# A change to a kernel

A Trainium2 kernel in raw Bass. Each change is traced through the code before it is run; then its result is given, and at the end why.

## The inputs

From the reference program:

~~~python
kernel_name = 'mk_seq_postln_d1_jaxref_r8_70a0e4'
~~~

The reference program's inputs, by name, type and shape:

~~~text
L0_attn_states: float32 [8, 256, 128]
L0_attn_Wq: float32 [128, 1024]
L0_attn_bq: float32 [1024]
L0_attn_Wk: float32 [128, 1024]
L0_attn_bk: float32 [1024]
L0_attn_Wv: float32 [128, 1024]
L0_attn_bv: float32 [1024]
L0_attn_Wo: float32 [1024, 128]
L0_attn_bo: float32 [128]
L0_ffn_centroids: float32 [8, 128]
L0_ffn_ln_g: float32 [8, 128]
L0_ffn_ln_b: float32 [8, 128]
L0_ffn_w1: float32 [8, 512, 128]
L0_ffn_b1: float32 [8, 512]
L0_ffn_w2: float32 [8, 128, 512]
L0_ffn_b2: float32 [8, 128]
~~~

## The kernel

This version passes the check below. Parts that the changes do not touch are left out, as marked.

~~~python
import math
from contextlib import ExitStack
import concourse.bass as bass
from concourse import mybir
from concourse.alu_op_type import AluOpType as ALU
ACT = mybir.ActivationFunctionType
AX = mybir.AxisListType
F32 = mybir.dt.float32
F32R = mybir.dt.float32r
BF16 = mybir.dt.bfloat16
F16 = mybir.dt.float16
I32 = mybir.dt.int32
U32 = mybir.dt.uint32
P = 128
EPS = 1e-5
BLOCK_TILES = 4
# ... lines 17 to 23 stand in the diff
VALUE_FACTOR = 4096.0
def value_units(k):
    if k < 0:
        return (0, 1)
    if k < 5:
        return ((2, 3), (4,), (5,), (6,), (7, 8))[k]
    return (k + 4,)
def bank_plan(groups):
    last = groups // 8 - 1
# ... lines 33 to 41 left out
def slot_plan(blocks):
    plan = {3: [("csum", 0, None)]}
    for b in range(blocks):
        for h in range(2):
            if b >= 1:
                plan.setdefault(8 * (b - 1) + 1 + h, []).append(("xT", b, h))
            plan.setdefault(8 * (b + 1) + 3 + h, []).append(("attn", b, h))
        plan.setdefault(8 * (b + 1) + 5, []).append(("aff", b, None))
# ... lines 50 to 56 stand in the diff
    E, F, _ = w1.shape
    N = B * S
    DH = 64
    C = HD // P
    BLOCKS = N // BLOCK
    FK = F // P
# ... lines 63 to 65 left out
    SLOTS = E * N + PAD_TILES * P
# ... lines 67 to 70 left out
    with ExitStack() as ctx:
        def sb(name, shape, dt=F32):
            return ctx.enter_context(nc.sbuf_tensor(name, shape, dt))
        def sem(name):
            return ctx.enter_context(nc.semaphore(name))
        ps_scores = ctx.enter_context(nc.psum_tensor("ps_scores", [P, 3, 512], F32))
        ps_ctx = ctx.enter_context(nc.psum_tensor("ps_ctx", [P, 2, 512], F32))
        ps_work = ctx.enter_context(nc.psum_tensor("ps_work", [P, WORK_BANKS, 512], F32))
        ps_proj = ctx.enter_context(nc.psum_tensor("ps_proj", [P, 512], F32))
        EX = BLOCK_TILES * DV
        beside = ps_ctx[:, :, EX:EX + P]
        beside_aff = ps_ctx[:, 0, EX + P:EX + P + BLOCK_TILES * E]
        beside_rank = ps_ctx[:, 1, EX + P:EX + P + BLOCK_TILES * E]
        ps_down = [ps_scores[:, 2, 0:D], ps_proj[:, 0:D]]
        ident = sb("ident", [P, P])
        before = sb("before", [P, P], BF16)
# ... lines 87 to 93 stand in the diff
        fill = sb("fill", [P, ROW])
        small_rows = sb("small_rows", [P, P])
        small = sb("small", [P, P])
        bv_parts = sb("bv_parts", [P, HD], F32R)
        b2_all = sb("b2_all", [P, E, D])
        x_all = sb("x_all", [P, N // P, D])
# ... lines 100 to 115 left out
        aT = sb("aT", [P, BLOCK])
        bv_row = sb("bv_row", [1, HD])
        y = sb("y", [P, BLOCK_TILES, D])
        stats = sb("stats", [P, BLOCK_TILES, 6])
        mv = sb("mv", [P, BLOCK_TILES, 2])
        squares = sb("squares", [P, 2, BLOCK_TILES, 1])
        roots = sb("roots", [P, 2, BLOCK_TILES, 1])
        rvar = sb("rvar", [P, BLOCK_TILES, 1])
# ... lines 124 to 139 stand in the diff
        seen = sb("seen", [P, E], BF16)
        block_sum = sb("block_sum", [P, E, 1])
        slot8 = sb("slot8", [P, BLOCK_TILES, E])
        slot8c = sb("slot8c", [P, BLOCK_TILES, E])
        slot_f = sb("slot_f", [P, BLOCK_TILES, 1])
        slot_i = sb("slot_i", [P, BLOCK_TILES], U32)
# ... lines 146 to 164 left out
        def over_weights(side, parts, width):
            at = taken[side]
            taken[side] += parts * width
            return free[side][:, at:taken[side]].rearrange("p (a d) -> p a d", a=parts)
        wst = over_weights(0, RING, WBC)
# ... lines 170 to 176 stand in the diff
        fz = over_weights(1, 2, D)
        sd3 = sb("sd3", [P, 2, 1])
# ... lines 179 to 191 left out
        bv_loaded = sem("bv_loaded")
        bv_cleared = sem("bv_cleared")
# ... lines 194 to 199 stand in the diff
        wk_split = sem("wk_split")
        wv_split = sem("wv_split")
# ... lines 202 to 204 left out
        dve_step = sem("dve_step")
# ... lines 206 to 216 left out
        beside_drained = sem("beside_drained")
        xT_split = sem("xT_split")
        yT_ready = sem("yT_ready")
        xsum_ready = sem("xsum_ready")
        aff_taken = sem("aff_taken")
        pay_ready = sem("pay_ready")
        cT_hi_ready = sem("cT_hi_ready")
        proj_filled = sem("proj_filled")
        proj_drained = sem("proj_drained")
# ... lines 226 to 229 left out
        top_ready = sem("top_ready")
        expneg_ready = sem("expneg_ready")
        chosen_ready = sem("chosen_ready")
        seen_ready = sem("seen_ready")
        slot_ready = sem("slot_ready")
        scatter_begun = sem("scatter_begun")
        scattered = sem("scattered")
# ... lines 237 to 239 left out
        slots_loaded = [sem(f"slots_loaded{n}") for n in range(LOADS)]
        wst_loaded = [sem(f"wst_loaded{n}") for n in range(RING)]
# ... lines 242 to 248 stand in the diff
        h_filled = sem("h_filled")
        hT_ready = sem("hT_ready")
# ... lines 251 to 253 left out
        stored = [sem(f"stored{n}") for n in range(LOADS)]
        GROUPS = 8 * BLOCKS
# ... lines 256 to 259 left out
        def work(kind, n):
            at = place_in_plan[(kind, n)]
# ... lines 262 to 265 left out
        def table_row(n, engine, most, tiles=TILES):
# ... lines 267 to 270 left out
        BQ, BK, BO, B1, LG, LB, CEN = 0, C, 2 * C, 2 * C + 1, 2 * C + 1 + E * FK, 2 * C + 1 + E * FK + E, 2 * C + 1 + E * FK + 2 * E
        SMALL = CEN + E
        N_SMALL = 5
        HALF = HD // 2
        block = ctx.enter_context(nc.Block())
        @block.sync
        def _(sp):
# ... lines 278 to 283 stand in the diff
                    if h == 0 and n == 1:
                        sp.dma_start(bv_row[:], bv.rearrange("(o n) -> o n", o=1)).then_inc(bv_loaded, 16)
            sp.dma_start(stage[:, 3 * HD:4 * HD].rearrange("p (c d) -> p c d", c=C),
                         Wo.rearrange("(c p) d -> p c d", p=P)).then_inc(wout_loaded, 16)
            sp.dma_start(x_all[:, BLOCK_TILES:, :], x_tiles[:, BLOCK_TILES:, :]).then_inc(x_loaded[1], 16)
            sp.wait_ge(exp_done, 2)
            sp.dma_start(w1n[:].rearrange("p (e k) d -> p e k d", e=E),
                         w1.rearrange("e (k p) d -> p e k d", p=P)).then_inc(wffn_loaded, 16)
            sp.dma_start(w2n[:], w2.rearrange("e d f -> d e f")).then_inc(wffn_loaded, 16)
            sp.dma_start(b2_all[:].rearrange("p e d -> p (e d)"),
                         b2.rearrange("e d -> (e d)").partition_broadcast(P)).then_inc(wffn_loaded, 16)
            sp.wait_ge(consts_ready, 1)
            tiles = SLOTS // P
            per = tiles // 4
            view = slots.rearrange("(n p) c -> p n c", p=P)
            for n in range(4):
                sp.dma_start(view[:, n * per:(n + 1) * per, :],
                             fill[:].unsqueeze(1).broadcast_to([P, per, ROW])).then_inc(slots_filled, 16)
            sp.wait_ge(table_ready, 1)
# ... lines 303 to 321 left out
        def _(pool):
            count = [0]
            def link(ins):
                count[0] += 1
                ins.then_inc(pool_step, 1)
                pool.wait_ge(pool_step, count[0])
            pool.memset(small_rows[:], 0.0).then_inc(memset_done, 1)
            link(pool.memset(ident[:], 0.0))
            pool.affine_select(out=ident[:], in_=ident[:], compare_op=ALU.not_equal, fill=1.0, base=0,
                               pattern=[[-1, P]], channel_multiplier=1).then_inc(ident_ready, 1)
            pool.memset(bv_parts[:].bitcast(F32), 0.0).then_inc(bv_cleared, 1)
            link(pool.memset(fill[:], 0.0))
            link(pool.iota(fill[:].bitcast(I32)[:, TOKEN:TOKEN + 1], pattern=[[0, 1]], base=N, channel_multiplier=1))
            pool.nop().then_inc(consts_ready, 1)
            link(pool.memset(ones[:], 1.0))
# ... lines 337 to 343 stand in the diff
            link(pool.memset(upto[:], 1.0))
            link(pool.affine_select(out=upto[:], in_=upto[:], compare_op=ALU.is_ge, fill=0.0, base=0,
                                    pattern=[[1, E], [-1, E]], channel_multiplier=0))
            link(pool.memset(v_hi[:, :, :, DH:DV], VALUE_FACTOR))
            link(pool.memset(log_factor[:], math.log(PROB_FACTOR)))
            link(pool.memset(pay[:], 0.0))
# ... lines 350 to 354 left out
            def mask(g, par):
                for part, (start, end, step) in enumerate(((0, 2 * BLOCK, S), (2 * BLOCK, 3 * BLOCK, P))):
                    pool.wait_ge(exp_done, 2 * g + part + 1)
                    v = probs[:, par, start:end].rearrange("p (n q) -> p n q", q=step)[:, :, 0:P]
                    pool.affine_select(out=v, in_=v, compare_op=ALU.is_ge, fill=0.0, base=0,
                                       pattern=[[0, 4], [1, P]], channel_multiplier=-1).then_inc(probs_masked, 1)
            def root(b):
                pool.wait_ge(var_ready, b + 1)
                pool.tensor_tensor(roots[:], squares[:], minus_half[:], ALU.pow).then_inc(rstd_ready, 1)
            def sum_xT(b):
                wait(pool, aff_taken, b)
                pool.wait_ge(xT_split, 2 * (b + 1))
                pool.tensor_tensor(yT[:], xT_hi[:, b % 2, :].bitcast(F32), xT_lo[:, b % 2, :].bitcast(F32),
                                   ALU.add).then_inc(xsum_ready, 1)
            def add_attn(b):
                pool.wait_ge(xsum_ready, b + 1)
                pool.wait_ge(proj_drained, b + 1)
                pool.tensor_tensor(yT[:], yT[:], aT[:], ALU.add).then_inc(yT_ready, 1)
            def scatter(b, t):
# ... lines 374 to 380 stand in the diff
            for k in range(GROUPS):
                i, s = k % 8, k // 8
# ... lines 383 to 385 left out
                if s >= 1 and i == 3:
                    add_attn(s - 1)
                if s >= 1 and i == 4:
                    root(s - 1)
                if s >= 2 and i < BLOCK_TILES:
# ... lines 391 to 397 stand in the diff
            for j in range(TILES):
                pool.wait_ge(fin_ready, j + 1)
                pool.indirect_dma_start(out_rows, bass.IndirectOffsetOnAxis(
                    ap=xg.bitcast(U32)[:, j % LOADS, TOKEN:TOKEN + 1], axis=0), fin[:, j % RING, :], None,
                    bounds_check=N - 1, oob_is_err=False).then_inc(stored[j % LOADS], 16)
            for q in range(LOADS):
                pool.wait_ge(stored[q], 16 * len(range(q, TILES, LOADS)))
        @block.scalar
        def _(act):
            def tanh_qk(g):
                for kind, dst, base in (("q", qT, BQ), ("k", kT, BK)):
                    b, n = work(kind, g)
                    act.wait_ge(work_filled[b], n)
                    act.activation(dst[:, g % 2, :], ps_work[:, b, :], ACT.Tanh,
                                   bias=small[:, base + g % 8:base + g % 8 + 1]).then_inc(work_drained[b], 1)
            def tanh_v(m):
# ... lines 414 to 416 left out
                act.activation(v32[:, m % 2, :], ps_work[:, b, :], ACT.Tanh).then_inc(work_drained[b], 1)
# ... lines 418 to 427 left out
            def high_ctx(g):
                b, n = work("ctxT", g)
                act.wait_ge(work_filled[b], n)
                act.copy(cT_hi[:, g % 2, :], ps_work[:, b, :]).then_inc(cT_hi_ready, 1)
            def tanh_out(b):
                act.wait_ge(proj_filled, b + 1)
                act.activation(aT[:], ps_proj[:], ACT.Tanh, bias=small[:, BO:BO + 1]).then_inc(proj_drained, 1)
            def exp_gate(blk):
                act.wait_ge(top_ready, blk + 1)
                act.activation(exp_neg[:], gate[:], ACT.Exp, scale=-1.0).then_inc(expneg_ready, 1)
            def high_weights(n, h):
                at = n * HD + h * HALF
                act.wait_ge(wqkv_loaded[n][h], 16)
                act.copy(w_hi[n][:, h * HALF:(h + 1) * HALF], stage[:, at:at + HALF]).then_inc(w_hi_ready[n][h], 1)
# ... lines 442 to 450 stand in the diff
            act.copy(small[:, 0:2 * C], ps_ctx[:, 0, 0:2 * C]).then_inc(small_ready, 1)
            high_weights(2, 0)
            act.wait_ge(small_ready, 1)
            tanh_qk(0)
            act.wait_ge(consts_ready, 2)
            for m in value_units(-1):
                tanh_v(m)
            high_weights(2, 1)
            act.wait_ge(small_turned, 2)
            act.copy(small[:, 2 * C:SMALL], ps_ctx[:, 1, 2 * C:SMALL]).then_inc(small_ready, 1)
            act.wait_ge(small_ready, 2)
            for k in range(GROUPS):
# ... lines 463 to 471 left out
                if k == GROUPS - 1:
                    high_probs(k)
                if k >= 2:
# ... lines 475 to 481 stand in the diff
                        tanh_v(m)
                if k == 0:
# ... lines 484 to 490 stand in the diff
                dst = wbv[:, n, 0:F] if n < E else w2T[:, (n - E) * F:(n - E + 1) * F]
# ... lines 492 to 502 stand in the diff
            act.wait_ge(scattered, 16 * BLOCKS * BLOCK_TILES)
            for j in range(RING):
                act.dma_start(xg[:, j, :], slots[bass.ds(first_rows[j], P), :]).then_inc(slots_loaded[j], 16)
            def relu(j):
                act.wait_ge(h_filled, j + 1)
                for k in range(FK):
                    act.activation(hT[:, j % 2, k * P:(k + 1) * P], ps_scores[:, j % 2, k * P:(k + 1) * P], ACT.Relu,
# ... lines 510 to 516 stand in the diff
            for j in range(TILES + 3):
                if j < TILES:
# ... lines 519 to 523 left out
        def _(dve):
            links = [0]
            def link(ins):
                links[0] += 1
                ins.then_inc(dve_step, 1)
                dve.wait_ge(dve_step, links[0])
            def low_weights(n, h):
                at = n * HD + h * HALF
                dve.wait_ge(w_hi_ready[n][h], 1)
                dve.tensor_tensor(w_lo[n][:, h * HALF:(h + 1) * HALF], stage[:, at:at + HALF],
                                  w_hi[n][:, h * HALF:(h + 1) * HALF],
                                  ALU.subtract).then_inc((wq_split, wk_split, wv_split)[n], 1)
            def split_bv(h):
                cols = slice(h * HALF, (h + 1) * HALF)
                link(dve.tensor_copy(bv_parts[0:1, cols], bv_row[:, cols]))
                dve.tensor_tensor(bv_parts[32:33, cols], bv_row[:, cols], bv_parts[0:1, cols],
                                  ALU.subtract).then_inc(bv_split, 1)
            def split_xT(blk, src, cols):
# ... lines 542 to 548 stand in the diff
                wait(dve, xsum_ready, blk - 1)
                hi, lo = (w[:, blk % 2, h * 2 * P:(h + 1) * 2 * P].rearrange("p (a c) -> p a c", a=2)
                          for w in (xT_hi, xT_lo))
                link(dve.tensor_copy(hi, src))
                dve.tensor_tensor(lo, src, hi, ALU.subtract).then_inc(beside_drained, 1)
                dve.sem_inc(xT_split, 1)
            def normalise(g):
# ... lines 556 to 558 left out
                dve.tensor_tensor(ctxn[:, g % 2].rearrange("p t h d -> p h t d"), c[:, :, :, 0:DH],
                                  rden[:].broadcast_to([P, 2, BLOCK_TILES, DH]), ALU.mult).then_inc(ctx_normed, 1)
            def low_probs(g, part):
                cols = (slice(0, 2 * BLOCK), slice(2 * BLOCK, 3 * BLOCK))[part]
                dve.wait_ge(p_hi_ready, 2 * g + part + 1)
                dve.tensor_tensor(p_lo[:, g % 2, cols], probs[:, g % 2, cols], p_hi[:, g % 2, cols],
                                  ALU.subtract).then_inc(probs_ready, 1)
            def split_v(m):
# ... lines 567 to 569 left out
                src, hi = v32[:, m % 2, :].rearrange("p (h d) -> p h d", d=DH), v_hi[:, t, heads, 0:DH]
                link(dve.tensor_scalar(hi, src, VALUE_FACTOR, None, ALU.mult))
                dve.scalar_tensor_tensor(out=v_lo[:, t, heads, :], in0=src, scalar=VALUE_FACTOR, in1=hi,
                                         op0=ALU.mult, op1=ALU.subtract).then_inc(v_split, 1)
            def low_ctx(g):
                b, n = work("ctxT", g)
                dve.wait_ge(cT_hi_ready, g + 1)
                dve.tensor_tensor(cT_lo[:, g % 2, :], ps_work[:, b, :], cT_hi[:, g % 2, :],
                                  ALU.subtract).then_inc(work_drained[b], 1)
            def stats_of(tiles):
                for t in tiles:
                    last = dve.bn_stats(stats[:, t, :], y[:, t, :])
                return last
            def moments():
                for t in range(BLOCK_TILES):
                    last = dve.bn_aggr(mv[:, t, :], stats[:, t, :])
                link(last)
                var = mv[:, :, 1:2]
                link(dve.tensor_scalar(squares[:, 0], var, EPS, None, ALU.add))
                dve.reciprocal(rvar[:], squares[:, 0])
# ... lines 590 to 597 stand in the diff
                dve.sem_inc(beside_drained, 1)
# ... lines 599 to 647 stand in the diff
            def take_ranks_beside(blk):
                add_region(beside_rank)
                dve.sem_inc(beside_drained, 1)
            def take_ranks(blk):
                b, n = work("rank", blk)
                dve.wait_ge(work_filled[b], n)
                add_region(ps_work[:, b, 0:BLOCK_TILES * E])
                dve.sem_inc(work_drained[b], 1)
            def place(blk):
# ... lines 657 to 659 left out
                dve.tensor_copy(pay[:].bitcast(I32)[:, :, TOKEN:TOKEN + 1], token_f[:]).then_inc(pay_ready, 1)
                dve.tensor_scalar(token_f[:], token_f[:], float(BLOCK), None, ALU.add)
            def place_slots(blk):
                link(dve.tensor_tensor(slot8c[:], slot8[:], chosen[:], ALU.mult))
                link(dve.tensor_reduce(slot_f[:], slot8c[:], AX.X, ALU.add))
                dve.tensor_copy(slot_i[:].unsqueeze(2), slot_f[:]).then_inc(slot_ready, 1)
# ... lines 666 to 672 stand in the diff
            dve.wait_ge(bv_cleared, 1)
# ... lines 674 to 682 stand in the diff
            dve.memset(seen[:], 0.0).then_inc(seen_ready, 1)
            def drain_beside(k):
                for kind, b, h in slots_of.get(k, ()):
                    if kind == "xT":
                        split_xT_beside(b, h)
# ... lines 688 to 694 stand in the diff
                        take_ranks_beside(b)
            dve.wait_ge(x_loaded[1], 16)
            for k in range(GROUPS):
# ... lines 698 to 713 left out
                if k == 1:
                    dve.wait_ge(wout_hi_ready, 1)
                    dve.tensor_tensor(w_lo[3][:], stage[:, 3 * HD:4 * HD], w_hi[3][:], ALU.subtract).then_inc(wout_split, 1)
# ... lines 717 to 721 left out
                if s >= 1 and i == (6 if s == BLOCKS - 1 else 7):
                    place(s - 1)
                    place_slots(s - 1)
            low_ctx(GROUPS - 2)
            normalise(GROUPS - 1)
            low_ctx(GROUPS - 1)
            wbv = wb[:].rearrange("p (e c) -> p e c", e=E)
# ... lines 729 to 742 stand in the diff
            link(dve.tensor_tensor(over[:], n_e[:].unsqueeze(2).broadcast_to([P, E, 16]),
                                   thresholds[:].unsqueeze(1).broadcast_to([P, E, 16]), ALU.is_gt))
            link(dve.tensor_reduce(tiles_e[:].unsqueeze(2), over[:], AX.X, ALU.add))
            dve.tensor_scalar(jump[:], tiles_e[:], -float(P), float(N), ALU.mult, ALU.add)
            link(dve.tensor_tensor(ends8[:], upto[:], tiles_e[:].unsqueeze(1).broadcast_to([P, E, E]), ALU.mult))
            link(dve.tensor_reduce(ends[:].unsqueeze(2), ends8[:], AX.X, ALU.add))
            link(dve.tensor_tensor(past[:], tile_ids[:].unsqueeze(2).broadcast_to([P, TILES, E]),
                                   ends[:].unsqueeze(1).broadcast_to([P, TILES, E]), ALU.is_ge))
            dve.tensor_scalar(row_of[:], tile_ids[:], float(P), None, ALU.mult)
            link(dve.tensor_tensor(past_t[:], past[:], jump[:].unsqueeze(1).broadcast_to([P, TILES, E]), ALU.mult))
            dve.tensor_reduce(exp_of[:].unsqueeze(2), past[:], AX.X, ALU.add)
            link(dve.tensor_reduce(skipped[:].unsqueeze(2), past_t[:], AX.X, ALU.add))
# ... lines 755 to 765 stand in the diff
                dve.wait_ge(wst_loaded[j % RING], 16 * (j // RING + 1))
                dve.tensor_scalar(hin[:, p, :], ps_work[:, p, 0:P], w[:, F + FK:F + FK + 1],
                                  w[:, F + FK + 1:F + FK + 2], ALU.mult, ALU.add).then_inc(hin_ready, 1)
            dve.wait_ge(table_ready, 1)
            experts = table_row(0, mybir.EngineType.DVE, E - 1)
            def add_b2(j):
                e = experts[j]
                dve.wait_ge(f_filled, j + 1)
                dve.tensor_tensor(fy[:, j % 2, :], ps_down[j % 2],
                                  b2_all[:].rearrange("p e d -> p (e d)")[:, bass.ds(e * D, D)],
                                  ALU.add).then_inc(f_drained, 1)
            def residual(j):
                dve.wait_ge(f_drained, j + 1)
                dve.wait_ge(twice_ready, j + 1)
                dve.scalar_tensor_tensor(out=fz[:, j % 2, :], in0=fy[:, j % 2, :],
                                         scalar=xg[:, j % LOADS, ALPHA:ALPHA + 1], in1=xx[:, j % RING, :],
                                         op0=ALU.mult, op1=ALU.add).then_inc(fz_ready, 1)
# ... lines 783 to 788 left out
            def inverse_out(j):
                dve.wait_ge(sdout_ready, j + 1)
                dve.reciprocal(rs3[:, j % 2, :], sd3[:, j % 2, :]).then_inc(rs3_ready, 1)
            def norm_out(j):
                p = j % 2
                dve.wait_ge(rs3_ready, j + 1)
                if j >= RING:
                    dve.wait_ge(stored[(j - RING) % LOADS], 16 * ((j - RING) // LOADS + 1))
# ... lines 797 to 803 stand in the diff
        @block.tensor
        def _(pe):
# ... lines 806 to 812 left out
            def transposes(b, tiles):
                for t in range(BLOCK_TILES):
                    last = pe.transpose(ps_work[:, b, t * P:(t + 1) * P], tiles[t], ident[:])
                last.then_inc(work_filled[b], 1)
            def product3(o, lhs, rhs, start=True, stop=True):
                pe.matmul(o, lhs[0], rhs[0], start=start, stop=False)
                pe.matmul(o, lhs[0], rhs[1], start=False, stop=False)
                return pe.matmul(o, lhs[1], rhs[0], start=False, stop=stop)
# ... lines 821 to 827 stand in the diff
                    pe.wait_ge(xT_split, 2 * (blk + 1))
                for w, kind in enumerate(("q", "k")):
# ... lines 830 to 835 left out
            def project_v(m):
                blk, t, half = m // 8, m % 4, m % 8 // 4
                if m in (0, 4):
                    pe.wait_ge(wv_split, 1 + half)
                    pe.wait_ge(bv_split, 1 + half)
                if m == 0:
                    pe.wait_ge(consts_ready, 2)
                if m % 8 == 0:
                    pe.wait_ge(xT_split, 2 * (blk + 1))
                b = fill_work("v", m)
                toks, cols = slice(t * P, (t + 1) * P), slice(half * 512, (half + 1) * 512)
                pe.matmul(ps_work[:, b, :], ones_rows[:], bv_parts[:, cols], start=True, stop=False)
                product3(ps_work[:, b, :], (xT_hi[:, blk % 2, toks], xT_lo[:, blk % 2, toks]),
                         (w_hi[2][:, cols], w_lo[2][:, cols]), start=False).then_inc(work_filled[b], 1)
            def scores(g):
                drained("k", g)
                par = g % 2
                def second_tile(hh, bb):
                    rows, o, at = slice(hh * DH, (hh + 1) * DH), bb * S + P, hh * S + bb * P
# ... lines 855 to 869 left out
            def contexts(g):
                pair, par = g % 8, g % 2
                if pair % 4 == 0:
                    pe.wait_ge(v_split, g // 4 * 4 + 4)
                pe.wait_ge(probs_ready, 2 * (g + 1))
                wait(pe, beside_drained, slots_before[g + 1])
                wait(pe, ctx_normed, g)
                for bb in range(2):
                    for hh in range(2):
                        h = 2 * pair + hh
                        first, second = hh * BLOCK + bb * S, 2 * BLOCK + hh * S + bb * P
                        for qt, kt, at in ((0, 0, first), (1, 0, first + P), (1, 1, second)):
                            cols, tok = slice(at, at + P), 2 * bb + kt
                            o = ps_ctx[:, hh, (2 * bb + qt) * DV:(2 * bb + qt + 1) * DV]
                            pe.matmul(o, p_hi[:, par, cols], v_hi[:, tok, h, :], start=(kt == 0), stop=False)
                            pe.matmul(o[:, 0:DH], p_hi[:, par, cols], v_lo[:, tok, h, :], start=False, stop=False)
                            last = pe.matmul(o, p_lo[:, par, cols], v_hi[:, tok, h, :], start=False,
                                             stop=(kt == qt))
                for kind, b, h in slots_of.get(g + 1, ()):
                    last = write_beside(kind, b, h)
                last.then_inc(ctx_ready, 1)
# ... lines 891 to 894 left out
            def project_out(g):
                blk, c = g // 8, g % 8
                if g == 0:
                    pe.wait_ge(wout_split, 1)
                if c == 0:
                    wait(pe, proj_drained, blk)
                drained("ctxT", g)
                cols = slice(c * P, (c + 1) * P)
                last = product3(ps_proj[:], (w_hi[3][:, cols], w_lo[3][:, cols]),
                                (cT_hi[:, g % 2, :], cT_lo[:, g % 2, :]), start=(c == 0), stop=(c == C - 1))
                if c == C - 1:
                    last.then_inc(proj_filled, 1)
            def two_beside(tiles):
                for n, tile in enumerate(tiles):
                    last = pe.transpose(beside[:, n, :], tile, ident[:])
# ... lines 910 to 926 left out
            def affinities(o):
                for t in range(BLOCK_TILES):
                    last = pe.matmul(o[:, t * E:(t + 1) * E], yT[:, t * P:(t + 1) * P], cenT[:], start=True, stop=True)
                return last
            def ranks(o):
                pe.matmul(o, before[:], chosen[:].rearrange("p t e -> p (t e)"), start=True, stop=False)
                pe.matmul(o, ones[:], seen[:].unsqueeze(1).broadcast_to([P, BLOCK_TILES, E]), start=False, stop=False)
                for t in range(BLOCK_TILES - 1):
                    later = BLOCK_TILES - 1 - t
                    last = pe.matmul(o[:, (t + 1) * E:], ones[:], chosen[:, t:t + 1, :].broadcast_to([P, later, E]),
                                     start=False, stop=(later == 1))
                return last
            def turn_attn(blk):
                pe.wait_ge(proj_drained, blk + 1)
                b = fill_work("attn", blk)
                transposes(b, [aT[:, t * P:(t + 1) * P] for t in range(BLOCK_TILES)])
            def last_affinities(blk):
                pe.wait_ge(yT_ready, blk + 1)
                b = fill_work("aff", blk)
                affinities(ps_work[:, b, 0:BLOCK_TILES * E]).then_inc(work_filled[b], 1)
            def last_ranks(blk):
                pe.wait_ge(chosen_ready, blk + 1)
                pe.wait_ge(seen_ready, blk + 1)
                b = fill_work("rank", blk)
                ranks(ps_work[:, b, 0:BLOCK_TILES * E]).then_inc(work_filled[b], 1)
            pe.wait_ge(ident_ready, 1)
            for n in range(WARM_MATMULS):
                pe.matmul(ps_scores[:, 0, 0:P], ident[:], ident[:], start=True, stop=True)
# ... lines 955 to 965 stand in the diff
                if k + 1 < GROUPS:
                    project_qk(k + 1)
                if k >= 1:
                    if k == 1:
                        pe.wait_ge(small_ready, 2)
                    contexts(k - 1)
# ... lines 972 to 978 left out
            def turn_weights(n):
                pe.wait_ge(exp_done, 2 * GROUPS)
                if n >= 3:
                    pe.wait_ge(turn_drained, n - 2)
                for k in range(FK):
                    src = w1n[:, n * FK + k, :] if n < E else w2n[:, n - E, k * P:(k + 1) * P]
# ... lines 985 to 1004 stand in the diff
            pe.matmul(ps_work[:, b, 0:E], ones[:], seen[:], start=True, stop=False)
# ... lines 1006 to 1018 stand in the diff
                    pe.wait_ge(hT_ready, FK * (j - 1))
                for k in range(FK):
                    last = pe.matmul(ps_scores[:, j % 2, k * P:(k + 1) * P], wst[:, j % RING, k * P:(k + 1) * P],
                                     hin[:, j % 2, :], start=True, stop=True)
                last.then_inc(h_filled, 1)
            def down(j):
                e = experts[j]
                pe.wait_ge(hT_ready, FK * (j + 1))
                if j >= 2:
                    pe.wait_ge(f_drained, j - 1)
                for k in range(FK):
                    last = pe.matmul(ps_down[j % 2], hT[:, j % 2, k * P:(k + 1) * P],
                                     w2T[:, bass.ds(e * F + k * P, D)], start=(k == 0), stop=(k == FK - 1))
                last.then_inc(f_filled, 1)
# ... lines 1033 to 1064 left out
~~~

## The check

Each version is built for the chip and then run in the instruction-level simulator with its race detector on. The run must end, and the outputs must be finite and agree with the reference within bounds. A version can fail by a data race, a semaphore race, a deadlock, NaN or inf, wrong values, a read of memory that it has not written, or a refusal by the build. The simulator fills memory that was never written with NaN and refuses most reads of bytes that still belong to an earlier tile. The race detector takes semaphore waits and drains, with what follows from them, as order. Queue order serves between TensorE's matmuls and transposes, except in the row-tile case below; on another engine it does not order a compute instruction's write after an earlier compute instruction's read, whatever the distance. It also counts as data races, when nothing orders them, two engines on one PSUM bank and 32-partition quadrant, reads included; two matmuls from different row tiles of one tiling mode into one bank and quadrant; and two Pool instructions in which different Q7 cores both read or both write the same 16 partitions, the cores being counted from each operand's start partition. A wait on an engine's compute instruction covers its earlier compute instructions. Most reads of SBUF or PSUM bytes last written under another tensor's name are refused, padding included.

## Change 1, to the kernel above

~~~diff
--- before.py
+++ after.py
@@ -17,7 +17,7 @@
 BLOCK = BLOCK_TILES * P
 PAD_TILES = 8
 ROW = P + 4
-ALPHA, TOKEN, RSTD = P, P + 1, P + 2
+ALPHA, TOKEN, BACK = P, P + 1, P + 2
 LOADS = 12
 RING = 4
 PROB_FACTOR = 16.0
@@ -50,7 +50,8 @@
         plan.setdefault(8 * (b + 1) + (6 if b == blocks - 2 else 7), []).append(("rank", b, None))
     return {k: v for k, v in plan.items() if k < 8 * blocks}
 WORK_BANKS = 2
-WARM_MATMULS = 14
+WARM_MATMULS = 8
+KEEP_WARM = 6
 def attention_moe(nc, x, Wq, bq, Wk, bk, Wv, bv, Wo, bo, cen, ln_g, ln_b, w1, b1, w2, b2, out):
     B, S, D = x.shape
     HD = Wq.shape[1]
@@ -87,7 +88,7 @@
         ones = sb("ones", [P, P], BF16)
         ones_rows = sb("ones_rows", [P, P], F32R)
         region = sb("region", [P, E])
-        expert_ids = sb("expert_ids", [P, E])
+        ids_below = sb("ids_below", [P, E])
         thresholds = sb("thresholds", [P, 16])
         upto = sb("upto", [P, E, E])
         tile_ids = sb("tile_ids", [P, TILES])
@@ -124,16 +125,16 @@
         inner = sb("inner", [P, BLOCK_TILES, 1])
         minus_half = sb("minus_half", [P, 2, BLOCK_TILES, 1])
         ones32 = sb("ones32", [P, P])
-        csum = sb("csum", [P, E])
-        mean_part = sb("mean_part", [P, BLOCK_TILES, E])
         gate = sb("gate", [P, BLOCK_TILES, 1])
+        both = sb("both", [P, BLOCK_TILES, 1])
         pay = sb("pay", [P, BLOCK_TILES, ROW])
         yT = sb("yT", [P, BLOCK])
         cenT = sb("cenT", [P, E])
         aff = sb("aff", [P, BLOCK_TILES, E])
-        top = sb("top", [P, BLOCK_TILES, 8])
-        top_at = sb("top_at", [P, BLOCK_TILES, 8], U32)
-        top_f = sb("top_f", [P, BLOCK_TILES, 1])
+        top = sb("top", [P, BLOCK_TILES, 1])
+        best = sb("best", [P, BLOCK_TILES, E])
+        best_id = sb("best_id", [P, BLOCK_TILES, E])
+        first = sb("first", [P, BLOCK_TILES, 1])
         exp_neg = sb("exp_neg", [P, BLOCK_TILES, 1])
         exp_one = sb("exp_one", [P, BLOCK_TILES, 1])
         chosen = sb("chosen", [P, BLOCK_TILES, E], BF16)
@@ -170,7 +171,6 @@
         xx = over_weights(0, RING, D)
         fin = over_weights(0, RING, D)
         xg = over_weights(1, LOADS, ROW)
-        nrm = over_weights(1, 2, D)
         hin = over_weights(1, 2, P)
         hT = over_weights(1, 2, FK * P)
         fy = over_weights(1, 2, D)
@@ -194,6 +194,7 @@
         small_loaded = sem("small_loaded")
         wffn_loaded = sem("wffn_loaded")
         small_turned = sem("small_turned")
+        first_x_turned = sem("first_x_turned")
         small_ready = sem("small_ready")
         slots_filled = sem("slots_filled")
         wq_split = sem("wq_split")
@@ -242,7 +243,6 @@
         fz_ready = sem("fz_ready")
         st3_ready = sem("st3_ready")
         rs3_ready = sem("rs3_ready")
-        nrm_ready = sem("nrm_ready")
         twice_ready = sem("twice_ready")
         nT_filled = sem("nT_filled")
         hin_ready = sem("hin_ready")
@@ -278,6 +278,11 @@
             x_tiles = x_rows.rearrange("(t p) d -> p t d", p=P)
             sp.dma_start(x_all[:, 0:BLOCK_TILES, :], x_tiles[:, 0:BLOCK_TILES, :]).then_inc(x_loaded[0], 16)
             for h in range(2):
+                if h == 1:
+                    sp.wait_ge(memset_done, 1)
+                    for row, n, src in ((BO, 1, bo.rearrange("(c p) -> c p", p=P)), (B1, E * FK, b1.rearrange("e (k p) -> (e k) p", p=P)),
+                                        (LG, E, ln_g), (LB, E, ln_b), (CEN, E, cen)):
+                        sp.dma_start(small_rows[row:row + n, :], src).then_inc(small_loaded, 16)
                 for n, w in enumerate((Wq, Wk, Wv)):
                     at = n * HD + h * HALF
                     sp.dma_start(stage[:, at:at + HALF], w[:, h * HALF:(h + 1) * HALF]).then_inc(wqkv_loaded[n][h], 16)
@@ -337,7 +342,7 @@
             link(pool.affine_select(out=before[:], in_=ones[:], compare_op=ALU.is_gt, fill=0.0, base=0,
                                     pattern=[[1, P]], channel_multiplier=-1))
             pool.iota(region[:], pattern=[[N, E]], base=0, channel_multiplier=0, allow_small_or_imprecise_dtypes=True)
-            pool.iota(expert_ids[:], pattern=[[1, E]], base=0, channel_multiplier=0, allow_small_or_imprecise_dtypes=True)
+            pool.iota(ids_below[:], pattern=[[1, E]], base=-E, channel_multiplier=0, allow_small_or_imprecise_dtypes=True)
             pool.iota(thresholds[:], pattern=[[P, 16]], base=0, channel_multiplier=0, allow_small_or_imprecise_dtypes=True)
             pool.iota(tile_ids[:], pattern=[[1, TILES]], base=0, channel_multiplier=0, allow_small_or_imprecise_dtypes=True)
             pool.iota(token_f[:], pattern=[[P, BLOCK_TILES]], base=0, channel_multiplier=1, allow_small_or_imprecise_dtypes=True)
@@ -374,7 +379,7 @@
                 if b == 0 and t == 0:
                     pool.wait_ge(slots_filled, 64)
                 pool.wait_ge(slot_ready, b + 1)
-                pool.wait_ge(pay_ready, b + 1)
+                pool.wait_ge(pay_ready, b + 1 + (b == BLOCKS - 1 and t >= 2))
                 pool.indirect_dma_start(slots, bass.IndirectOffsetOnAxis(ap=slot_i[:, t:t + 1], axis=0),
                                         pay[:, t, :], None, bounds_check=SLOTS - 1,
                                         oob_is_err=False).then_inc(scattered, 16)
@@ -391,7 +396,6 @@
                     scatter(s - 2, i)
             for t in range(BLOCK_TILES):
                 scatter(BLOCKS - 2, t)
-            add_attn(BLOCKS - 1)
             root(BLOCKS - 1)
             for t in range(BLOCK_TILES):
                 scatter(BLOCKS - 1, t)
@@ -442,9 +446,6 @@
             act.wait_ge(memset_done, 1)
             act.dma_start(small_rows[BQ:BQ + C, :], bq.rearrange("(c p) -> c p", p=P)).then_inc(qk_bias_loaded, 16)
             act.dma_start(small_rows[BK:BK + C, :], bk.rearrange("(c p) -> c p", p=P)).then_inc(qk_bias_loaded, 16)
-            for row, n, src in ((BO, 1, bo.rearrange("(c p) -> c p", p=P)), (B1, E * FK, b1.rearrange("e (k p) -> (e k) p", p=P)),
-                                (LG, E, ln_g), (LB, E, ln_b), (CEN, E, cen)):
-                act.dma_start(small_rows[row:row + n, :], src).then_inc(small_loaded, 16)
             high_weights(0, 0)
             high_weights(1, 0)
             act.wait_ge(small_turned, 1)
@@ -475,7 +476,7 @@
                     high_ctx(k - 2)
                 if k < GROUPS - 1:
                     high_probs(k)
-                if s >= 1 and i == (5 if s == BLOCKS - 1 else 6):
+                if s >= 1 and i == 6:
                     exp_gate(s - 1)
                 for m in value_units(k):
                     if m < GROUPS:
@@ -484,7 +485,6 @@
                     high_weights(0, 1)
                     high_weights(1, 1)
             high_ctx(GROUPS - 2)
-            high_ctx(GROUPS - 1)
             wbv = wb[:].rearrange("p (e c) -> p e c", e=E)
             def drain_turned(n):
                 act.wait_ge(turned, n + 1)
@@ -492,11 +492,13 @@
                 act.copy(dst, ps_scores[:, n % 3, :]).then_inc(turn_drained, 1)
             for n in range(2):
                 drain_turned(n)
+            high_ctx(GROUPS - 1)
+            drain_turned(2)
             tanh_out(BLOCKS - 1)
-            for n in range(2, 10):
+            for n in range(3, 11):
                 drain_turned(n)
             exp_gate(BLOCKS - 1)
-            for n in range(10, 16):
+            for n in range(11, 16):
                 drain_turned(n)
             act.wait_ge(table_ready, 1)
             first_rows = table_row(1, mybir.EngineType.Activation, SLOTS - P, RING)
@@ -510,7 +512,8 @@
                                    bias=wst[:, j % RING, F + k:F + k + 1]).then_inc(hT_ready, 1)
             def twice(j):
                 act.wait_ge(slots_loaded[j % LOADS], 16 * (j // LOADS + 1))
-                act.mul(xx[:, j % RING, :], xg[:, j % LOADS, 0:D], 2.0).then_inc(twice_ready, 1)
+                act.mul(xx[:, j % RING, :], xg[:, j % LOADS, 0:D],
+                        xg[:, j % LOADS, BACK:BACK + 1]).then_inc(twice_ready, 1)
             def deviation(j):
                 act.wait_ge(mvout_ready, j + 1)
                 act.activation(sd3[:, j % 2, :], mv3[:, j % 2, 1:2], ACT.Sqrt, bias=eps[:]).then_inc(sdout_ready, 1)
@@ -542,7 +545,7 @@
                 link(dve.tensor_copy(xT_hi[:, blk % 2, cols], src))
                 return dve.tensor_tensor(xT_lo[:, blk % 2, cols], src, xT_hi[:, blk % 2, cols], ALU.subtract)
             def split_first_xT():
-                dve.wait_ge(small_turned, 1)
+                dve.wait_ge(first_x_turned, 1)
                 split_xT(0, ps_proj[:], slice(0, BLOCK)).then_inc(xT_split, 2)
             def split_xT_beside(blk, h):
                 src = beside
@@ -590,8 +593,6 @@
                 link(dve.scalar_tensor_tensor(out=inner[:], in0=squares[:, 0], scalar=EPS, in1=var, op0=ALU.mult,
                                               op1=ALU.add))
                 dve.tensor_tensor(squares[:, 1], inner[:], rvar[:], ALU.mult).then_inc(var_ready, 1)
-                link(dve.tensor_tensor(mean_part[:], mv[:, :, 0:1].broadcast_to([P, BLOCK_TILES, E]),
-                                       csum[:].unsqueeze(1).broadcast_to([P, BLOCK_TILES, E]), ALU.mult))
             def residual_beside(blk, h):
                 at = blk * BLOCK_TILES + 2 * h
                 link(dve.tensor_tensor(y[:, 2 * h:2 * h + 2, :], beside, x_all[:, at:at + 2, :], ALU.add))
@@ -599,49 +600,51 @@
                 link(stats_of((2 * h, 2 * h + 1)))
                 if h == 1:
                     moments()
-            def residual_1(blk):
+            def last_residual():
+                blk = BLOCKS - 1
                 b, n = work("attn", blk)
                 dve.wait_ge(work_filled[b], n)
                 dve.tensor_tensor(y[:].rearrange("p t d -> p (t d)"), ps_work[:, b, :],
                                   x_all[:, blk * BLOCK_TILES:(blk + 1) * BLOCK_TILES, :].rearrange("p t d -> p (t d)"),
                                   ALU.add).then_inc(work_drained[b], 1)
                 dve.wait_ge(work_drained[b], n)
-                link(stats_of(range(BLOCK_TILES)))
-                moments()
             def layer_norm_1(blk):
                 dve.wait_ge(rstd_ready, blk + 1)
                 wait(dve, scattered, 16 * BLOCK_TILES * blk)
-                for t in range(BLOCK_TILES):
-                    dve.tensor_scalar(pay[:, t, 0:D], y[:, t, :], mv[:, t, 0:1], roots[:, 0, t, :],
-                                      ALU.subtract, ALU.mult)
-                dve.tensor_copy(pay[:, :, RSTD:RSTD + 1], roots[:, 1])
-            def take_csum():
-                link(dve.tensor_copy(csum[:], beside_aff[:, 0:E]))
-                dve.sem_inc(beside_drained, 1)
-            def subtract_mean(src):
-                link(dve.tensor_tensor(aff[:], src.rearrange("p (t e) -> p t e", e=E), mean_part[:], ALU.subtract))
+                link(dve.tensor_tensor(both[:], roots[:, 0], roots[:, 1], ALU.mult))
+                normed_rows(range(BLOCK_TILES))
+                way_back()
+            def normed_rows(tiles):
+                for t in tiles:
+                    last = dve.tensor_scalar(pay[:, t, 0:D], y[:, t, :], mv[:, t, 0:1], both[:, t, :],
+                                             ALU.subtract, ALU.mult)
+                return last
+            def way_back():
+                dve.scalar_tensor_tensor(out=pay[:, :, BACK:BACK + 1], in0=squares[:, 1], scalar=2.0, in1=roots[:, 1],
+                                         op0=ALU.mult, op1=ALU.mult)
+            def centre_centroids():
+                dve.scalar_tensor_tensor(out=cenT[:], in0=beside_aff[:, 0:E], scalar=-1.0 / D, in1=cenT[:],
+                                         op0=ALU.mult, op1=ALU.add).then_inc(beside_drained, 1)
             def take_aff_beside(blk):
-                subtract_mean(beside_aff)
+                link(dve.tensor_copy(aff[:], beside_aff.rearrange("p (t e) -> p t e", e=E)))
                 dve.sem_inc(beside_drained, 1)
                 dve.sem_inc(aff_taken, 1)
+            def choose(blk):
+                link(dve.tensor_reduce(top[:], aff[:], AX.X, ALU.max))
+                link(dve.tensor_tensor(best[:], aff[:], top[:].broadcast_to([P, BLOCK_TILES, E]), ALU.is_ge))
+                link(dve.tensor_tensor(best_id[:], best[:], ids_below[:].unsqueeze(1).broadcast_to([P, BLOCK_TILES, E]),
+                                       ALU.mult))
+                link(dve.tensor_reduce(first[:], best_id[:], AX.X, ALU.min))
+                dve.tensor_tensor(chosen[:], ids_below[:].unsqueeze(1).broadcast_to([P, BLOCK_TILES, E]),
+                                  first[:].broadcast_to([P, BLOCK_TILES, E]), ALU.is_equal).then_inc(chosen_ready, 1)
             def take_aff(blk):
                 b, n = work("aff", blk)
                 dve.wait_ge(work_filled[b], n)
-                subtract_mean(ps_work[:, b, 0:BLOCK_TILES * E])
+                link(dve.tensor_copy(aff[:], ps_work[:, b, 0:BLOCK_TILES * E].rearrange("p (t e) -> p t e", e=E)))
                 dve.sem_inc(work_drained[b], 1)
-            def choose(blk):
-                for t in range(BLOCK_TILES):
-                    last = dve.max(top[:, t, :], aff[:, t, :])
-                link(last)
-                for t in range(BLOCK_TILES):
-                    last = dve.max_index(top_at[:, t, :], top[:, t, :], aff[:, t, :])
-                link(last)
-                link(dve.tensor_copy(top_f[:], top_at[:, :, 0:1]))
-                dve.tensor_tensor(chosen[:], expert_ids[:].unsqueeze(1).broadcast_to([P, BLOCK_TILES, E]),
-                                  top_f[:].broadcast_to([P, BLOCK_TILES, E]), ALU.is_equal).then_inc(chosen_ready, 1)
             def scale_gate(blk):
                 dve.wait_ge(rstd_ready, blk + 1)
-                dve.tensor_tensor(gate[:], top[:, :, 0:1], roots[:, 0], ALU.mult).then_inc(top_ready, 1)
+                dve.tensor_tensor(gate[:], top[:], roots[:, 0], ALU.mult).then_inc(top_ready, 1)
             def add_region(src):
                 link(dve.tensor_tensor(slot8[:], src.rearrange("p (t e) -> p t e", e=E),
                                        region[:].unsqueeze(1).broadcast_to([P, BLOCK_TILES, E]), ALU.add))
@@ -666,7 +669,6 @@
                 if blk < BLOCKS - 1:
                     link(dve.tensor_reduce(block_sum[:], chosen[:].rearrange("p t e -> p e t"), AX.X, ALU.add))
                     dve.tensor_tensor(seen[:].unsqueeze(2), seen[:].unsqueeze(2), block_sum[:], ALU.add).then_inc(seen_ready, 1)
-            dve.wait_ge(small_ready, 1)
             split_first_xT()
             low_weights(0, 0)
             low_weights(1, 0)
@@ -674,9 +676,9 @@
             dve.wait_ge(bv_loaded, 16)
             split_bv(0)
             low_weights(2, 0)
-            split_bv(1)
             for m in value_units(-1):
                 split_v(m)
+            split_bv(1)
             low_weights(2, 1)
             dve.wait_ge(small_ready, 2)
             dve.tensor_copy(cenT[:], small[:, CEN:CEN + E])
@@ -688,7 +690,7 @@
                     elif kind == "attn":
                         residual_beside(b, h)
                     elif kind == "csum":
-                        take_csum()
+                        centre_centroids()
                     elif kind == "aff":
                         take_aff_beside(b)
                     else:
@@ -729,14 +731,23 @@
             dve.tensor_copy(wbv[:, :, F:F + FK], small[:, B1:B1 + E * FK].rearrange("p (e k) -> p e k", e=E))
             dve.tensor_copy(wbv[:, :, F + FK:F + FK + 1], small[:, LG:LG + E].unsqueeze(2))
             dve.tensor_copy(wbv[:, :, F + FK + 1:F + FK + 2], small[:, LB:LB + E].unsqueeze(2))
-            residual_1(BLOCKS - 1)
+            dve.wait_ge(xsum_ready, BLOCKS)
+            dve.wait_ge(proj_drained, BLOCKS)
+            dve.tensor_tensor(yT[:], yT[:], aT[:], ALU.add).then_inc(yT_ready, 1)
+            last_residual()
             take_aff(BLOCKS - 1)
             choose(BLOCKS - 1)
-            layer_norm_1(BLOCKS - 1)
-            scale_gate(BLOCKS - 1)
+            link(stats_of(range(BLOCK_TILES)))
+            moments()
             take_ranks(BLOCKS - 1)
             place_slots(BLOCKS - 1)
+            dve.wait_ge(scattered, 16 * BLOCK_TILES * (BLOCKS - 1))
+            scale_gate(BLOCKS - 1)
+            link(dve.tensor_tensor(both[:], roots[:, 0], roots[:, 1], ALU.mult))
+            normed_rows((0, 1))
+            way_back()
             place(BLOCKS - 1)
+            normed_rows((2, 3)).then_inc(pay_ready, 1)
             b, n = work("count", 0)
             dve.wait_ge(work_filled[b], n)
             link(dve.tensor_copy(n_e[:], ps_work[:, b, 0:E]))
@@ -755,11 +766,6 @@
             dve.tensor_scalar(table[:, 0, 0:TILES], exp_of[:], float(E - 1), None, ALU.min)
             link(dve.tensor_tensor(table[:, 1, 0:TILES], row_of[:], skipped[:], ALU.add))
             dve.sem_inc(table_ready, 1)
-            def norm_in(j):
-                q = j % LOADS
-                dve.wait_ge(slots_loaded[q], 16 * (j // LOADS + 1))
-                dve.tensor_scalar(nrm[:, j % 2, :], xg[:, q, 0:D], xg[:, q, RSTD:RSTD + 1], None,
-                                  ALU.mult).then_inc(nrm_ready, 1)
             def scale_in(j):
                 p, w = j % 2, wst[:, j % RING, :]
                 dve.wait_ge(nT_filled, j + 1)
@@ -797,7 +803,7 @@
                 dve.tensor_scalar(fin[:, j % RING, :], fz[:, p, :], mv3[:, p, 0:1], rs3[:, p, :], ALU.subtract,
                                   ALU.mult).then_inc(fin_ready, 1)
             for j in range(-2, TILES + 3):
-                for stage_of, at in ((scale_in, j + 1), (norm_in, j + 2), (add_b2, j - 2), (inverse_out, j - 3),
+                for stage_of, at in ((scale_in, j + 1), (add_b2, j - 2), (inverse_out, j - 3),
                                      (residual, j - 2), (norm_out, j - 3), (stats_out, j - 2), (moments_out, j - 2)):
                     if 0 <= at < TILES:
                         stage_of(at)
@@ -821,7 +827,8 @@
             def turn_first_x():
                 pe.wait_ge(x_loaded[0], 16)
                 for t in range(BLOCK_TILES):
-                    pe.transpose(ps_proj[:, t * P:(t + 1) * P], x_all[:, t, :], ident[:])
+                    last = pe.transpose(ps_proj[:, t * P:(t + 1) * P], x_all[:, t, :], ident[:])
+                last.then_inc(first_x_turned, 1)
             def project_qk(g):
                 blk, i = g // 8, g % 8
                 if i == 0:
@@ -955,11 +962,13 @@
             turn_first_x()
             pe.wait_ge(qk_bias_loaded, 32)
             pe.transpose(ps_ctx[:, 0, 0:2 * C], small_rows[0:2 * C, :], ident[0:2 * C, 0:2 * C]).then_inc(small_turned, 1)
+            for n in range(KEEP_WARM):
+                pe.matmul(ps_scores[:, 0, 0:P], ident[:], ident[:], start=True, stop=True)
             project_qk(0)
+            for m in value_units(-1):
+                project_v(m)
             pe.wait_ge(small_loaded, 16 * N_SMALL)
             pe.transpose(ps_ctx[:, 1, 0:P], small_rows[:], ident[:]).then_inc(small_turned, 1)
-            for m in value_units(-1):
-                project_v(m)
             for k in range(GROUPS):
                 i, s = k % 8, k // 8
                 scores(k)
@@ -985,20 +994,21 @@
                     last = pe.transpose(ps_scores[:, n % 3, k * P:(k + 1) * P], src, ident[:])
                 last.then_inc(turned, 1)
             turn_ctx(GROUPS - 2)
-            project_out(GROUPS - 3)
-            contexts(GROUPS - 1)
             pe.wait_ge(wffn_loaded, 48)
             for n in range(0, 3):
                 turn_weights(n)
+            contexts(GROUPS - 1)
+            project_out(GROUPS - 3)
             turn_ctx(GROUPS - 1)
             project_out(GROUPS - 2)
+            turn_weights(3)
             project_out(GROUPS - 1)
-            turn_weights(3)
-            turn_attn(BLOCKS - 1)
             for n in range(4, 6):
                 turn_weights(n)
+            turn_attn(BLOCKS - 1)
+            turn_weights(6)
             last_affinities(BLOCKS - 1)
-            for n in range(6, 10):
+            for n in range(7, 9):
                 turn_weights(n)
             last_ranks(BLOCKS - 1)
             b = fill_work("count", 0)
@@ -1006,13 +1016,13 @@
             for t in range(BLOCK_TILES):
                 last = pe.matmul(ps_work[:, b, 0:E], ones[:], chosen[:, t, :], start=False, stop=(t == BLOCK_TILES - 1))
             last.then_inc(work_filled[b], 1)
-            for n in range(10, 16):
+            for n in range(9, 16):
                 turn_weights(n)
             def turn_n(j):
-                pe.wait_ge(nrm_ready, j + 1)
+                pe.wait_ge(slots_loaded[j % LOADS], 16 * (j // LOADS + 1))
                 if j >= 2:
                     pe.wait_ge(hin_ready, j - 1)
-                pe.transpose(ps_work[:, j % 2, 0:P], nrm[:, j % 2, :], ident[:]).then_inc(nT_filled, 1)
+                pe.transpose(ps_work[:, j % 2, 0:P], xg[:, j % LOADS, 0:D], ident[:]).then_inc(nT_filled, 1)
             def up(j):
                 pe.wait_ge(hin_ready, j + 1)
                 if j >= 2:
~~~

### Trace

1. Hunks in order.
 - Column `RSTD` becomes `BACK`, same index P+2.
 - `WARM_MATMULS` 14 to 8, plus `KEEP_WARM = 6` into `ps_scores` bank 0.
 - `expert_ids` becomes `ids_below`. `csum`, `mean_part`, `top_at`, `top_f` go; `both`, `best`, `best_id`, `first` come; `top` shrinks to one column.
 - `nrm` and `nrm_ready` go; `first_x_turned` comes.
 - The five `small_rows` loads move from ACT to SP.
 - `scatter` waits for one more `pay_ready` for the last block's t >= 2. Pool's last `add_attn` moves to DVE.
 - ACT reorders `high_ctx(GROUPS - 1)`, the drains and `exp_gate`. `twice` scales by `xg[..BACK]`.
 - DVE: `moments` loses its last link, `layer_norm_1` multiplies by `both`, `centre_centroids` rewrites `cenT`, `choose` is rewritten. The start and the last block's tail are reordered.
 - PE: start and tail reordered; `turn_n` reads `xg` directly.

2. Start. DVE drops `small_ready` 1 and waits `first_x_turned` 1, set on the fourth transpose into `ps_proj`; that covers the read. The KEEP_WARM matmuls write bank 0 of `ps_scores`, nobody reads it before `scores(0)`, and both writers are TensorE in queue order. SP waits `memset_done` 1 before writing rows BO and up. The first PE transpose reads rows 0:2C only, so these are disjoint. The second waits `small_loaded` 80, which five DMAs of 16 give.

3. Can the early `project_v(0)`, `project_v(1)` block? They need `wv_split` 1 and `bv_split` 1, from `low_weights(2,0)` and `split_bv(0)`, both before `split_v`. ACT reaches `tanh_v` after `tanh_qk(0)` and needs `small_turned` 1 only; its wait for 2 comes after. `split_bv(1)` writes columns 512 up while units 0 and 1 read 0:512. No cycle.

4. Centroids. `ones32` sums of `cenT` go to `beside_aff[:, 0:E]`; the new value is cen − sum/D, and y·(cen − sum/D) equals y·cen − mean·sum. The PE read precedes `ctx_ready`, which DVE's drain follows. The rewrite's own `.then_inc(beside_drained, 1)` is counted by `wait(pe, beside_drained, slots_before[g + 1])` before slot 13, the first `aff`. One increment replaces one increment. in0 is in PSUM and in1 in SBUF, a single PSUM tensor.

5. `choose`. best times (id − E) is negative for a maximum and 0 otherwise; the min gives the lowest index minus E, and `is_equal` picks one expert. Every producer before a reader is linked. `ids_below` is written by Pool iota in the same place as `expert_ids`.

6. Normalisation. squares[1] = eps + var/(var+eps), roots[1] = squares[1]^-0.5. The payload is n·roots1, BACK = 2·squares1·roots1, and the product is 2n, as `xx` was. The direct transpose of `xg` equals the old `nrm`. Padding rows have zeros from `fill`. The unlinked write of `squares[:, 1]` is read in `way_back` only after `rstd_ready`, which Pool raises after `var_ready`; that closes it.

7. Tail for deadlock. PE `turn_weights(3)` needs `turn_drained` 1; ACT has drained 0 and 1 before `high_ctx(GROUPS - 1)`. `turn_weights(6)` needs 4, given by `drain_turned(3)` after `tanh_out`, whose input `project_out(GROUPS - 1)` is already issued. ACT's drains up to n=10 need PE turns 9 and 10, behind `last_ranks`; that waits `chosen_ready`, which DVE gives without `exp_gate`. The order is acyclic as far as printed.

8. `pay_ready`. Before the last block it is BLOCKS−1. `place` makes BLOCKS, `normed_rows((2, 3))` makes BLOCKS+1. Scatter t=0,1 waits BLOCKS, t=2,3 waits BLOCKS+1. Rows of tiles 2 and 3 are written while 0 and 1 are read, disjoint. Before any of these `pay` writes stands `dve.wait_ge(scattered, 16 * BLOCK_TILES * (BLOCKS - 1))`, so `pay` is safe against block BLOCKS−2.

9. That same wait guarded more than `pay`. In the old tail the order was `layer_norm_1` (with `wait(dve, scattered, 16 * BLOCK_TILES * blk)`), `scale_gate`, `take_ranks`, `place_slots`. Now it is `take_ranks(BLOCKS - 1)`, `place_slots(BLOCKS - 1)`, and only then the `scattered` wait. `place_slots` writes `slot_i[:].unsqueeze(2)`, a single [P, 4] buffer. The scatter of block BLOCKS−2 reads `ap=slot_i[:, t:t + 1]`, four times, issued by Pool after its GROUPS loop. Does anything else order those reads before the write?

10. Follow DVE's waits up to that write. `xsum_ready` BLOCKS comes from `sum_xT`, which waits `aff_taken` and `xT_split`, not a scatter; its call site is left out, and a place in the loop precedes the final scatters. `proj_drained` is ACT's `tanh_out`. The `attn`, `aff` and `rank` `work_filled` waits are PE's; PE waits `yT_ready` and `chosen_ready`, both now DVE's own, and `seen_ready`. `work_drained`, links: DVE's own. `yT_ready` for the last block formerly came from Pool after the issued scatters; even that path is gone. `rstd_ready` BLOCKS, from Pool's `root` after the scatters, is waited only in `scale_gate`, after `place_slots`, and Pool's issue would not prove the DMA's read complete anyway.

11. Numbers: `scattered` need only have the count from blocks up to BLOCKS−3 (waited in `layer_norm_1(BLOCKS - 2)`, 64·(BLOCKS−2)). The last 64, four DMAs of 16, are uncovered when `slot_i` is overwritten. The middle blocks are fine: `place_slots(s - 1)` follows a `layer_norm_1(s - 1)` that has waited for all scatters of block s−2, the call in lines left out. Could BLOCKS be 1? `scatter(BLOCKS - 2, t)` and `x_loaded[1]` for later tiles need at least two.

12. Remaining: `turn_n` waits `slots_loaded`, so its RAW is closed; the reload of `xg` is in left-out lines. `over_weights` only shrinks. `act.mul` with a [P,1] scale is a form the ScalarE instruction takes.

13. Forecast: the write of `slot_i` by `place_slots(BLOCKS - 1)` has no order with block BLOCKS−2's indirect DMAs that read it. The race detector should report this SBUF write after read. If values went wrong it would be a consequence; the race is met first.

Verdict before the run: it fails with a data race (chance of passing: 6 in 100).

### Result

The version failed with a data race.

~~~text
RaceCondition: Single-core race (core 0)
WRITE(slot_i) without proper synchronization with prior op READ(slot_i) that updates scattered to 144, but this WRITE only waited on scattered >= 128.
Prior Instruction I-701 :  PL DMACopy out=[dt.float32@slots_set:[[132, 17408], [1, 132]]] in=[dt.float32@pay_set:[[528, 128], [1, 132]], dt.uint32@slot_i_set:[[4, 128], [1, 1]], R[Pool_val_17407_699]] queue=qPoolDynamic mode=Copy oob_is_err=False cce_op=AluOpType.bypass single_packet=False ant_dge_precooked=False  update:S[scattered]+=16
Current Instruction I-2411 : DVE TensorCopy wait:S[dve_step]>=139 out=[dt.uint32@slot_i_set:[[4, 128], [1, 4]]] in=[dt.float32@slot_f_set:[[4, 128], [1, 4]]]  update:S[slot_ready]++1
~~~

## Trying a fix

Steps 9 to 11 found this. The current WRITE is `place_slots(BLOCKS - 1)`. The READ, I-701, raises `scattered` to 144, the first of block BLOCKS−2's four DMAs; DVE's last wait was for 128. The wait for all four must precede `place_slots`.

~~~diff
--- before.py
+++ after.py
@@ -741,6 +741,6 @@
             moments()
             take_ranks(BLOCKS - 1)
+            dve.wait_ge(scattered, 16 * BLOCK_TILES * (BLOCKS - 1))
             place_slots(BLOCKS - 1)
-            dve.wait_ge(scattered, 16 * BLOCK_TILES * (BLOCKS - 1))
             scale_gate(BLOCKS - 1)
             link(dve.tensor_tensor(both[:], roots[:, 0], roots[:, 1], ALU.mult))
~~~

With 128 equal to 64·(BLOCKS−2), BLOCKS is 4 and the moved wait asks for 192, which covers all four reads of `slot_i`; it still precedes the `pay` writes. Pool issues those scatters before `root(BLOCKS - 1)` and needs only `slot_ready` and `pay_ready` BLOCKS−1, so no cycle appears. No count changes. The remaining risk is a second fault hidden in the reordered tail or in the reload of `xg`, whose lines are left out. Chance of passing: 87 in 100.

The patched version passed the check.

The run confirms the order and the absence of a deadlock for the simulator; the patched version was not run on a chip. The patch cures the fault: all four DMAs have completed before `slot_i` is rewritten. It gives up the overlap of `place_slots(BLOCKS - 1)` with those DMAs, while `take_ranks(BLOCKS - 1)` stays ahead of the wait. A second `slot_i` buffer, alternated by block, would be another place to mend.

## Why change 1 failed

In the passing kernel `layer_norm_1(BLOCKS - 1)`, with its own wait on `scattered`, came before `place_slots(BLOCKS - 1)`, and so protected `slot_i` as well as `pay`. The rule comes from the message and from the Trainium skill's page "DMA: Bandwidth & Descriptors": the ordering available is the full completion count. On a chip nothing holds the write back, so block 2's rows could be scattered to block 3's slots (not run).

The trace in hindsight. The forecast before the first run was right and its cause is the real one. Steps 9 to 11 decided it and hold. Step 11's middle blocks rest on the `layer_norm_1` call in left-out lines, step 10 on the unseen call of `sum_xT`, and step 4's `ones32` sum is a guess from a name. The clean run of the patched version settles, for the simulator, the doubts over tail deadlock, `choose`, the centred centroids and the split `pay_ready`.

To carry over. When a tail is reordered around a wait on DMA completion, list every buffer those DMAs read, index tensors as well as payload, and check that each next write still comes after a wait that covers those DMAs.
